# A change to a kernel

A Trainium2 kernel in raw Bass. Each change is traced through the code before it is run; then its result is given, and at the end why.

## The inputs

The reference program's inputs, by name, type and shape:

~~~text
x: float32 [3125, 256]
src: int32 [53125]
dst: int32 [53125]
edge_attr_10: float32 [53125, 10]
edge_attr_4: float32 [53125, 4]
L0_gnn_Wq: float32 [256, 256]
L0_gnn_bq: float32 [256]
L0_gnn_Wk: float32 [256, 256]
L0_gnn_bk: float32 [256]
L0_gnn_Wv: float32 [256, 256]
L0_gnn_bv: float32 [256]
L0_gnn_Ws: float32 [256, 256]
L0_gnn_bs: float32 [256]
L0_mix_Wqkv: float32 [1536, 256]
L0_mix_Wout: float32 [256, 512]
L0_mix_bout: float32 [256]
L0_ffn_gate_w: float32 [256, 8]
L0_ffn_gate_b: float32 [8]
L0_ffn_w1: float32 [8, 256, 1024]
L0_ffn_b1: float32 [8, 1024]
L0_ffn_w2: float32 [8, 1024, 256]
L0_ffn_b2: float32 [8, 256]
L1_gnn_w_00_0: float32 [64, 64]
L1_gnn_w_11_0: float32 [64, 64]
L1_gnn_w_01_1: float32 [64, 64]
L1_gnn_w_10_1: float32 [64, 64]
L1_gnn_fc_w1: float32 [10, 64]
L1_gnn_fc_w2: float32 [64, 1]
L1_mix_Wq: float32 [256, 256]
L1_mix_bq: float32 [256]
L1_mix_Wk: float32 [256, 256]
L1_mix_bk: float32 [256]
L1_mix_Wv: float32 [256, 256]
L1_mix_bv: float32 [256]
L1_mix_Wfc: float32 [256, 256]
L1_mix_bfc: float32 [256]
L1_ffn_W_gat: float32 [256, 16]
L1_ffn_att_src: float32 [4, 4]
L1_ffn_att_dst: float32 [4, 4]
L1_ffn_b_gat: float32 [16]
L1_ffn_ln_gamma: float32 [16]
L1_ffn_ln_beta: float32 [16]
L1_ffn_W1: float32 [4, 256, 512]
L1_ffn_b1: float32 [4, 512]
L1_ffn_W2: float32 [4, 512, 256]
L1_ffn_b2: float32 [4, 256]
L1_ffn_edge_index: int32 [2, 32768]
~~~

## The kernel

This version passes the check below. Parts that the changes do not touch are left out, as marked.

~~~python
import itertools
from contextlib import ExitStack
import concourse.bass as bass
from concourse import mybir
from concourse.bass import ds
F32 = mybir.dt.float32
I32 = mybir.dt.int32
BF = mybir.dt.bfloat16
ALU = mybir.AluOpType
ACT = mybir.ActivationFunctionType
AX = mybir.AxisListType
P = 128
N = 3125
D = 256
NB = (N + P - 1) // P
NPAD = NB * P
LAST = N - (NB - 1) * P
KC = D // P
# ... lines 19 to 33 left out
NH = NB + 1
H2 = 4
assert T1 % U == 0 and T2 % U == 0
B5 = 5
# ... lines 38 to 40 left out
CAP = -(-5 * N // (4 * NE))
SLOTS = NE * CAP
NX = 4
# ... lines 44 to 46 left out
class Chain:
    def __init__(self, eng, sem, base=0):
        self.eng, self.sem, self.base, self.n = eng, sem, base, 0
    def link(self, ins):
        self.n += 1
        ins.then_inc(self.sem, 1)
        self.eng.wait_ge(self.sem, self.base + self.n)
# ... lines 54 to 61 left out
    def sb(self, name, shape, dt=F32):
        return self.stack.enter_context(self.nc.sbuf_tensor(name, shape, dt))
    def ps(self, name, shape, dt=F32):
        return self.stack.enter_context(self.nc.psum_tensor(name, shape, dt))
    def sem(self, name):
        sem = self.nc.alloc_semaphore(name)
        Scope.used.append(sem)
        return sem
# ... lines 70 to 74 left out
def wide(ap, shape):
    return ap.to_broadcast(shape)
# ... lines 77 to 139 left out
        self.link = s.sb(name + "link", [P, 2, groups])
# ... lines 141 to 147 left out
        self.turned = [s.ps(name + f"turned{j}", [P, 512]) for j in range(2)]
        self.wide_end = self.turned[0]
        self.block_dram = nc.dram_tensor(name + "block_of_step", [groups * P], I32, kind="Internal").ap()
        self.flagged, self.blocked, self.loaded, self.cmp_done, self.spread, self.ready, self.got, self.chain, self.flipped, self.bdone = (
            s.sem(name + x) for x in ("flagged", "blocked", "loaded", "cmp_done", "spread", "ready", "got", "chain", "flipped", "bdone"))
# ... lines 153 to 224 left out
        c.link(v.scalar_tensor_tensor(out=cut[:, 5], in0=cut[:, 2], scalar=float(P), in1=cut[:, 4],
                                      op0=ALU.mult, op1=ALU.add))
# ... lines 227 to 246 left out
        c.link(v.scalar_tensor_tensor(out=flags[:, :, :], in0=tmp[:, :, :], scalar=RESET, in1=valid[:, :, :],
                                      op0=ALU.mult, op1=ALU.mult))
# ... lines 249 to 287 left out
        bank = [s.ps(name + f"bank{j}", [P, 4, P]) for j in range(min(J, 8))]
        assert J <= 4
        run = ExpertPass(nc, k, s, name + "x_", x1, xnT)
        chain, turned, masked, summed, across, carried, back, final, expd, gone = (
            s.sem(name + q) for q in ("chain", "turned", "masked", "summed", "across", "carried", "back", "final", "expd", "gone"))
# ... lines 293 to 397 left out
        self.noted, self.chain, self.inverse, self.rooted = (s.sem(name + q) for q in ("noted", "chain", "inverse", "rooted"))
# ... lines 399 to 404 left out
        parts, t, chain, inverse, rooted = self.parts, self.t, self.chain, self.inverse, self.rooted
# ... lines 406 to 475 left out
        bank = [s.ps(f"turn_bank{j}", [P, 512]) for j in range(8)]
        turned, kept = s.sem("turned"), s.sem("kept")
# ... lines 478 to 500 left out
def normed_block(nc, k, act, b, slot, sem):
    nc.scalar.activation(slot, k.X[:, ds(b, 1), :].rearrange("p b d -> p (b d)"), ACT.Identity,
                         bias=k.shift[:, ds(b, 1)], scale=k.rstd[:, ds(b, 1)]).then_inc(sem, 1)
AT_COUNT, AT_CUTS, AT_MARK = 1, 5, 11
def project0(nc, k, pj, q_parts, kv_tab, pairs, e):
    PER = 5
    LASTT = NB // B5 - 1
    with Scope(nc) as s:
        xn = s.sb("p0_xn", [P, B5, D])
        bias = s.sb("p0_bias", [P, 3 * D])
        xT = s.sb("p0_xT", [P, B5, KC, P])
# ... lines 512 to 519 left out
        ps_t = s.ps("p0_t", [P, KC, P])
# ... lines 521 to 524 left out
        normed, turned, kept, ab_done, ab_used, m_done, squared, k_kept, heads, chain, zeroed, centred, dotted = (
# ... lines 526 to 529 left out
        spread, biased = s.sem("p0_spread"), s.sem("p0_biased")
# ... lines 531 to 533 left out
        with nc.Block(no_gpsimd_drain=True) as block:
            @block.scalar
            def _(act):
                act.sem_inc(k_kept, 1)
                def norm(b, j):
                    act.wait_ge(turned, b + 1)
                    normed_block(nc, k, act, b, xn[:, j, :], normed)
                def turn(i, last=False):
                    for j in range(B5):
                        b = i * B5 + j
                        if not (last and j == B5 - 1):
                            norm(b + 1, (j + 1) % B5)
                        act.wait_ge(m_done, b + 1)
                        nc.scalar.activation(sq[:, :, :], ps_m[:, :, :], ACT.Square).then_inc(squared, 1)
                        nc.scalar.activation(kv[:, j, 0:K8, :], ps_m[:, 0:K8, :], ACT.Copy).then_inc(k_kept, 1)
                        act.wait_ge(inverse, b + 1)
                        nc.scalar.activation(st[:, 2, 0:K8], st[:, 1, 0:K8], ACT.Sqrt).then_inc(rooted, 1)
# ... lines 551 to 575 left out
                    def link(n, ins):
                        ins.then_inc(split, 1)
                        pool.wait_ge(split, i * (5 * B5) + (n + 1))
# ... lines 579 to 590 left out
            def _(pe):
                def turned_block(b, j):
                    pe.wait_ge(normed, b + 1)
                    pe.wait_ge(kept, b + 1)
                    for c in range(KC):
                        ins = nc.tensor.transpose(ps_t[:, c, :], xn[:, j, c * P:(c + 1) * P], k.ident[:, :])
                    ins.then_inc(turned, 1)
# ... lines 598 to 603 left out
                def turn(i, last=False):
                    for j in range(B5):
                        b = i * B5 + j
                        pe.wait_ge(kept, b + 2)
                        pe.wait_ge(ab_used, b + 1)
                        for ps, lo, n in ((ps_a, 0, 512), (ps_b, 512, 256)):
                            for c in range(KC):
                                ins = nc.tensor.matmul(ps[:, 0:n], xT[:, j, c, :], pj.Wqkv[:, c, lo:lo + n],
                                                       start=(c == 0), stop=(c == KC - 1))
                        ins.then_inc(ab_done, 1)
                        if not (last and j == B5 - 1):
                            turned_block(b + 1, (j + 1) % B5)
                        pe.wait_ge(k_kept, b + 1)
                        pe.wait_ge(heads, b + 1)
                        for n in range(2):
                            for c in range(KC):
                                ins = nc.tensor.matmul(ps_m[:, 8 * n:8 * n + 8, :].rearrange("p h d -> p (h d)"), xT[:, j, c, :],
                                                       pj.mix_kvT[:, c, n * 512:(n + 1) * 512], start=(c == 0), stop=(c == KC - 1))
                        ins.then_inc(m_done, 1)
                        product((j - 1) % B5)
                        if b == AT_COUNT + 2:
                            steps.widen(pe)
                        if b == AT_MARK + 5:
                            steps.flip(pe)
# ... lines 628 to 644 left out
            def _(dve):
# ... lines 646 to 661 left out
                def keep(b, j):
                    dve.wait_ge(turned, b + B5 + 1)
                    v.tensor_copy(xT[:, j], ps_t[:, :, :]).then_inc(kept, 1)
                def turn(i, first=False, last=False):
                    c = Chain(dve, chain, i * (PER * B5))
                    for j in range(B5):
                        b = i * B5 + j
                        if not first:
                            dve.wait_ge(out[j], i * 16)
                        dve.wait_ge(parted, b + 1)
                        dve.wait_ge(ab_done, b + 1)
                        v.tensor_tensor(qkv[:, j, 0:512], ps_a[:, :], bias[:, 0:512], ALU.add)
                        v.tensor_tensor(qkv[:, j, 512:768], ps_b[:, 0:D], bias[:, 512:768], ALU.add).then_inc(ab_used, 1)
                        if not (last and j == B5 - 1):
                            keep(b + 1, (j + 1) % B5)
                        dve.wait_ge(squared, b + 1)
                        c.link(v.tensor_reduce(st[:, 0], sq[:, :, :], AX.X, ALU.add))
                        c.link(v.tensor_scalar(st[:, 0], st[:, 0], 1.0 / DH, EPS, ALU.mult, ALU.add))
                        c.link(v.reciprocal(st[:, 1], st[:, 0]))
                        c.link(v.tensor_tensor(st[:, 1, 0:K8], st[:, 1, 0:K8], st[:, 1, K8:MH], ALU.mult))
                        dve.sem_inc(inverse, 1)
                        dve.wait_ge(rooted, b + 1)
                        c.link(v.tensor_tensor(kv[:, j, K8:MH, :], ps_m[:, K8:MH, :], wide(st[:, 2, 0:K8].unsqueeze(2), [P, K8, DH]), ALU.mult))
                        dve.sem_inc(heads, 1)
                        if b == AT_COUNT:
                            steps.count(dve)
                        if b == AT_CUTS:
                            steps.cuts_begin(dve)
                        if b == AT_CUTS + 1:
                            steps.cuts_end(dve)
                        if b == AT_MARK:
                            steps.mark_rows(dve)
                        if b == AT_MARK + 1:
                            steps.mark_valid(dve)
                        if b == AT_MARK + 2:
                            steps.mark_flags(dve, 0)
                        if b == AT_MARK + 3:
                            steps.mark_flags(dve, 1)
                        if b == AT_MARK + 6:
                            steps.settle_rows(dve)
                        if b == AT_MARK + 7:
                            steps.settle_holes(dve)
                    assert c.n == PER * B5
# ... lines 705 to 717 left out
def mixer_matrix0(nc, k, pj):
    with Scope(nc) as s:
        ps = [s.ps(f"g0_{q}", [P, 512]) for q in range(6)]
        t = s.sb("g0_t", [P, 4, D])
        ready, done = s.sem("g0_ready"), s.sem("g0_done")
# ... lines 723 to 757 left out
def attention(nc, k, e, q_parts, kv_tab, acc):
# ... lines 759 to 764 left out
    with Scope(nc) as s:
# ... lines 766 to 771 left out
        nothing = s.sb("at_nothing", [P, W], BF)
# ... lines 773 to 776 left out
        link = s.sb("at_link", [H1, 2, 2, B16])
# ... lines 778 to 788 left out
        ps_t = s.ps("at_t", [P, 512])
# ... lines 790 to 806 left out
        with nc.Block(no_gpsimd_drain=True) as block:
# ... lines 808 to 841 left out
            def _(act):
# ... lines 843 to 856 left out
                def first(j):
# ... lines 858 to 862 left out
                    a(first_hot[:, j % 2:j % 2 + 1], hot_n[:, 4 * j % NHOT, 0:1], ACT.Copy).then_inc(firsted, 1)
# ... lines 864 to 910 left out
            def _(pe):
# ... lines 912 to 957 left out
                for j in range(batches + 1):
# ... lines 959 to 970 left out
                    if j < batches:
                        pe.wait_ge(scored, j + 1)
                        pe.wait_ge(diffed, j)
                        nc.tensor.transpose(by_row, score[:, j % 2].rearrange("p t h -> p (t h)"), k.ident[:, :]).then_inc(turned, 1)
                    if j < batches:
# ... lines 976 to 981 left out
                        nc.tensor.matmul(entering, k.head_row[:, :], ends[:, j % 2, :], start=True, stop=True).then_inc(spread, 1)
                        fetch(at + 11)
                        pe.wait_ge(maxed, j + 1)
                        nc.tensor.transpose(by_max, bwd, k.ident[:, :]).then_inc(returned, 1)
# ... lines 986 to 989 left out
            def _(dve):
# ... lines 991 to 1006 left out
                def reduce(S, x):
# ... lines 1008 to 1011 left out
                    v.tensor_reduce(score[:, hh // 4 % 2, x * Q4:(x + 1) * Q4, :],
                                    kv[:, slot(hh), 0:D].rearrange("p u (h d) -> p u h d", d=HD), AX.X, ALU.add).then_inc(reduced, 1)
# ... lines 1014 to 1030 left out
                def rescale(j):
# ... lines 1032 to 1039 left out
                    row = acc[:, ds(b, 1), D:W].rearrange("p a h -> p (a h)")
# ... lines 1041 to 1051 left out
                for j in range(batches + 1):
# ... lines 1053 to 1093 left out
                    if not last:
# ... lines 1095 to 1100 left out
                        dve.sem_inc(linked, 1)
                        multiply(at + 9)
                        dve.wait_ge(spread, j + 1)
                        c.link(v.tensor_tensor(pick[:, :, :], entering.rearrange("p (a t) -> p a t", t=18)[:, :, 0:B16],
                                               wide(k.step_mask[:, :].unsqueeze(1), [P, 2, B16]), ALU.mult))
                        c.link(v.tensor_reduce(enter[:, :], pick[:, :, :], AX.X, ALU.add))
# ... lines 1107 to 1114 left out
                        if j:
                            dve.wait_ge(faded, j)
                            v.scalar_tensor_tensor(out=fade_diag[:, :], in0=wide(fade[:, h:h + 1], [H1, H1]), scalar=-1.0,
                                                   in1=k.ident[0:H1, 0:H1], op0=ALU.add, op1=ALU.mult).then_inc(squared, 1)
                dve.wait_ge(added, duos)
def combine0(nc, k, acc, stats):
    with Scope(nc) as s:
        xn = s.sb("c0_xn", [P, B5, D])
        bias = s.sb("c0_bias", [P, D])
        spread, ready, biased = (s.sem("c0_" + q) for q in ("spread", "ready", "biased"))
        xT = s.sb("c0_xT", [P, B5, KC, P])
        rd = s.sb("c0_rd", [P, NB, H1])
        ps_t = [s.ps(f"c0_t{j}", [P, 512]) for j in range(2)]
        ps_o = [s.ps(f"c0_o{j}", [P, 512]) for j in range(B5)]
        normed, turned, kept, done, chain = (s.sem("c0_" + q) for q in ("normed", "turned", "kept", "done", "chain"))
        HD = D // H1
# ... lines 1131 to 1140 stand in the diff
                for b in range(NB):
                    pool.wait_ge(normed, b + 1)
                    xb = k.X[:, b, :]
                    nc.gpsimd.tensor_tensor(xb, xb, bias[:, :], ALU.add).then_inc(biased, 1)
            @block.tensor
            def _(pe):
                def turned_block(b, j):
                    pe.wait_ge(normed, b + 1)
                    pe.wait_ge(kept, b + (2 if j == 0 else 1))
                    for c in range(KC):
                        ins = nc.tensor.transpose(ps_t[j % 2][:, c * P:(c + 1) * P], xn[:, j, c * P:(c + 1) * P], k.ident[:, :])
                    ins.then_inc(turned, 1)
                def turn(i, last=False):
                    for j in range(B5):
                        b = i * B5 + j
# ... lines 1156 to 1161 stand in the diff
                nc.tensor.matmul(ps_o[0][:, 0:D], k.ones[0:1, :], k.bias_s[:, 0:D], start=True, stop=True).then_inc(spread, 1)
                pe.sem_inc(turned, B5)
                pe.wait_ge(ready, 1)
                turned_block(0, 0)
                for i in range(0, NB // B5 - 1):
                    turn(i)
                turn(NB // B5 - 1, last=True)
            @block.vector
            def _(dve):
# ... lines 1171 to 1191 stand in the diff
                        dve.wait_ge(done, b + 1)
# ... lines 1193 to 1202 stand in the diff
        FC = FE // P
        self.nc, self.a = nc, a
        self.space = s.sb("x0_space", [P, 28, U, P], BF)
        flat = self.space[:, :, :, :].rearrange("p i u d -> p (i u d)").bitcast(F32)
        self.w1 = flat[:, 0:2 * KC * FE].rearrange("p (j c f) -> p j c f", j=2, c=KC)
        self.w2 = flat[:, 2 * KC * FE:2 * KC * FE + 2 * FC * D].rearrange("p (j c f) -> p j c f", j=2, c=FC)
        self.b1 = s.sb("x0_b1", [P, 2, FC])
        self.got = [s.sem(f"x0_got{j}") for j in range(2)]
    def load(self, sp, e):
        self.load1(sp, e)
        self.load2(sp, e)
    def load1(self, sp, e):
        a, j = self.a, e % 2
        sp.dma_start(self.w1[:, j], a["L0_ffn_w1"][e].rearrange("(c p) f -> p c f", p=P)).then_inc(self.got[j], 16)
        sp.dma_start(self.b1[:, j], a["L0_ffn_b1"][e].rearrange("(c p) -> p c", p=P), allow_slow_non_contiguous=True).then_inc(self.got[j], 16)
# ... lines 1218 to 1220 left out
def experts0(nc, k, a, x0, buf, out_buf, pairs, pair, place_i):
# ... lines 1222 to 1224 left out
    with Scope(nc) as s:
        b2 = s.sb("x0_b2", [P, 2, D])
        rows = s.sb("x0_rows", [P, 2, len(TC), D])
        xT = s.sb("x0_xT", [P, 2, KC, CAP])
        hid = s.sb("x0_hid", [P, FC, CAP])
        y = s.sb("x0_y", [P, 2, len(TC), D])
        ps_t = [s.ps(f"x0_t{c}", [P, 512]) for c in range(KC)]
        ps_h = [s.ps(f"x0_h{j}", [P, 512]) for j in range(2)]
        ps_y = [s.ps(f"x0_y{j}", [P, 512]) for j in range(2)]
        turned, kept, h_done, h_kept, y_done, y_kept, used = (
            s.sem("x0_" + q) for q in ("turned", "kept", "h_done", "h_kept", "y_done", "y_kept", "used"))
# ... lines 1236 to 1238 left out
        with nc.Block(no_gpsimd_drain=True) as block:
            @block.sync
            def _(sp):
                for i in range(0, NE // 2):
                    for j in range(2):
                        e = i * 2 + j
                        sp.wait_ge(used, e + 1)
                        for c, (o, n) in enumerate(TC):
                            sp.dma_start(rows[0:n, j, c, :], buf[ds(e * CAP + o, n), :]).then_inc(got[j], 16)
# ... lines 1248 to 1251 left out
                        sp.dma_start(b2[:, j, :], wide(a["L0_ffn_b2"][ds(e, 1), :], [P, D])).then_inc(got[j], 16)
# ... lines 1253 to 1265 left out
            def _(pe):
                pe.sem_inc(used, 2)
                def turn_rows(i, e, j):
                    pe.wait_ge(got[j], i * (16 * NL) + 16 * NL)
                    pe.wait_ge(kept, e + 1)
                    for c in range(KC):
                        for q, (o, n) in enumerate(TC):
                            ins = nc.tensor.transpose(ps_t[c][:, o:o + n], rows[0:n, j, q, c * P:(c + 1) * P], k.ident[0:n, 0:n])
                    ins.then_inc(turned, 1)
                def expert(i, j, last=False):
                    e = i * 2 + j
                    pe.wait_ge(kept, e + 2)
                    for f in range(FC):
                        pe.wait_ge(h_kept, e * FC + (f + 1))
                        for c in range(KC):
                            ins = nc.tensor.matmul(ps_h[f % 2][:, 0:CAP], w1[:, j, c, f * P:(f + 1) * P], xT[:, j, c, :],
# ... lines 1282 to 1293 left out
                    pe.sem_inc(used, 1)
# ... lines 1295 to 1301 left out
            def _(act):
                act.sem_inc(h_kept, 2)
                for i in range(0, NE // 2):
                    for j in range(2):
                        e = i * 2 + j
                        for f in range(FC):
                            act.wait_ge(h_done, e * FC + (f + 1))
                            nc.scalar.activation(hid[:, f, :], ps_h[f % 2][:, 0:CAP], ACT.Relu, bias=b1[:, j, f:f + 1]).then_inc(h_kept, 1)
                        act.wait_ge(y_kept, e * len(TC) + (2 + len(TC)))
                        for q, (o, n) in enumerate(TC):
                            act.dma_start(out_buf[ds(e * CAP + o, n), :], y[0:n, j, q, :]).then_inc(out[j], 16)
# ... lines 1313 to 1315 left out
            def _(dve):
                v = nc.vector
                dve.sem_inc(kept, 1)
                dve.sem_inc(y_kept, 2)
                def keep(e, j):
                    dve.wait_ge(turned, e + 1)
                    v.tensor_copy(xT[:, j, 0, :], ps_t[0][:, 0:CAP])
                    v.tensor_copy(xT[:, j, 1, :], ps_t[1][:, 0:CAP]).then_inc(kept, 1)
                def turn(i, first=False, last=False):
                    for j in range(2):
                        e = i * 2 + j
                        if not (last and j == 1):
                            keep(e + 1, 1 - j)
                        if not first:
                            dve.wait_ge(out[j], i * (16 * len(TC)))
                        for q, (o, n) in enumerate(TC):
                            dve.wait_ge(y_done, e * len(TC) + (q + 1))
                            v.tensor_tensor(y[0:n, j, q, :], ps_y[q % 2][0:n, 0:D], b2[0:n, j, :], ALU.add).then_inc(y_kept, 1)
# ... lines 1334 to 1338 left out
def return0(nc, k, out_buf, slot_i, factor, ef, angular, stats, pairs, pair, place_i, x0):
    with Scope(nc) as s:
# ... lines 1341 to 1344 left out
        chain, cleared, added = s.sem("re_chain"), s.sem("re_cleared"), s.sem("re_added")
        got = [s.sem(f"re_got{g}") for g in range(NB // B5)]
        hidden = [ef.h, x0.w2[:, 0].rearrange("p c f -> p (c f)").rearrange("p (t q) -> p t q", q=ef.Q)]
        ps_h, ps_r = ef.banks(s, "re_ef")
# ... lines 1349 to 1403 left out
def sort_and_route(nc, k, edge_index, pairs, pair, place_i, buf, slot_i, factor, ef, x0):
# ... lines 1405 to 1409 left out
    with Scope(nc) as s:
# ... lines 1411 to 1430 left out
        last = s.sb("so_last", [P, NH, 2 * U])
# ... lines 1432 to 1440 left out
        xn, xT = spare[:, 0:2], spare[:, 2:4].rearrange("p x (c t) -> p x c t", t=P)
# ... lines 1442 to 1444 left out
        S = [P, NB, NE]
# ... lines 1446 to 1454 left out
        ps_t = [s.ps(f"so_t{q}", [P, U // 2, P]) for q in range(2)]
        ps_g = [s.ps(f"so_g{h}", [P, 512]) for h in range(2)]
        ps_c = [ps_s[h].rearrange("p u d -> p (u d)")[:, 0:U * NH] for h in range(2)]
        ps_b = ps_t[0].rearrange("p u d -> p (u d)")[:, 0:2 * NH].rearrange("p (a n) -> p a n", a=2)
        got, iotas, chain, cleared, high, hot, counted, kept, tabled, summed, based = (
            s.sem("so_" + q) for q in ("got", "iotas", "chain", "cleared", "high", "hot", "counted", "kept", "tabled", "summed", "based"))
        turned, lowered, alike, ordered, begun, rounded, split, found, picked, ended, placed = (
            s.sem("so_" + q) for q in ("turned", "lowered", "alike", "ordered", "begun", "rounded", "split", "found", "picked", "ended",
                                       "placed"))
        sought, reduced = (s.sem("so_" + q) for q in ("sought", "reduced"))
        normed, turned_x, kept_x, done, taken, spread = (
            s.sem("r0_" + q) for q in ("normed", "turned", "kept", "done", "taken", "spread"))
        asked, exped, chosen, ranked, routed, zeroed, emptied, ready = (
            s.sem("r0_" + q) for q in ("asked", "exped", "chosen", "ranked", "routed", "zeroed", "emptied", "ready"))
# ... lines 1469 to 1472 left out
        with nc.Block(no_gpsimd_drain=True) as block:
            @block.sync
            def _(sp):
# ... lines 1476 to 1493 left out
                for load, first in ((x0.load1, 2 * LENT), (x0.load2, 2 * LENT + 2 * per)):
                    for e in range(2):
                        sp.wait_ge(turned, 2 * (first + (e + 1) * per))
                        load(sp, e)
            @block.gpsimd
            def _(pool):
# ... lines 1500 to 1510 left out
                for i in range(turns):
                    if i < NB:
                        n = P if i < NB - 1 else LAST
                        pool.wait_ge(ready, i + 1)
# ... lines 1515 to 1527 left out
            def _(pe):
                def turn_block(b):
                    pe.wait_ge(normed, b + 1)
# ... lines 1531 to 1535 left out
                def score_block(b):
                    pe.wait_ge(kept_x, b + 1)
                    if b >= 2:
                        pe.wait_ge(taken, b - 1)
                    for x in range(KC):
                        ins = nc.tensor.matmul(ps_g[b % 2][:, 0:NE], xT[:, b % 2, x, :], k.gate[:, x, :], start=(x == 0), stop=(x == KC - 1))
                    ins.then_inc(done, 1)
                nc.tensor.matmul(ps_g[0][:, 0:NE], k.ones[0:1, :], k.gate_b[:, :], start=True, stop=True).then_inc(spread, 1)
                pe.wait_ge(spread, 2)
# ... lines 1545 to 1781 left out
        self.first, self.turns = first, last - first
# ... lines 1783 to 1820 left out
        self.zeroed, self.got_w, self.hid, self.acted, self.radial, self.taken, self.turned_in = (
            s.sem("ef_" + q) for q in ("zeroed", "got_w", "hid", "acted", "radial", "taken", "turned_in"))
# ... lines 1823 to 1892 left out
def gram1(nc, k, x_tab, sums, e, ef, angular, factor, acc, pairs, pair, place_i):
    with Scope(nc) as s:
        xn = s.sb("g1_xn", [P, B5, D + 1])
# ... lines 1896 to 1901 left out
        bank = [s.ps(f"ef_bank{g}", [P, 4, P]) for g in range(G1)]
        by_step, made, faced, copied, emptied = (s.sem("ef_" + q) for q in ("by_step", "made", "faced", "copied", "emptied"))
        normed, used, zeroed, done, moved = (s.sem("g1_" + q) for q in ("normed", "used", "zeroed", "done", "moved"))
# ... lines 1905 to 1907 left out
        with nc.Block(no_gpsimd_drain=True) as block:
# ... lines 1909 to 1923 left out
            def _(sp):
                for i in range(0, NB // B5):
                    for j in range(B5):
                        sp.wait_ge(laid, i * B5 + j + 1)
                        sp.dma_start(x_tab[ds((i * B5 + j) * P, P), :], xp[:, j, :]).then_inc(out[j], 16)
# ... lines 1929 to 1931 left out
            def _(pe):
                pe.sem_inc(used, B5)
# ... lines 1934 to 1936 left out
                for i in range(0, NB // B5):
                    for j in range(B5):
                        pe.wait_ge(normed, i * B5 + j + 1)
# ... lines 1940 to 1949 left out
                pe.sem_inc(done, 1)
# ... lines 1951 to 1955 left out
            def _(dve):
                v = nc.vector
                v.memset(zero[:, :], 0.0).then_inc(zeroed, 1)
                v.memset(xn[:, :, D:D + 1], 1.0).then_inc(zeroed, 1)
                def lay(b):
                    j = b % B5
                    dve.wait_ge(normed, b + 1)
# ... lines 1963 to 1965 left out
                    v.tensor_copy(xp[:, j, 64:D].rearrange("p (m i) -> p m i", m=3),
                                  xn[:, j, 64:D].rearrange("p (i m) -> p m i", m=3)).then_inc(laid, 1)
# ... lines 1968 to 1982 left out
                dve.wait_ge(done, 1)
# ... lines 1984 to 1991 left out
def mixer_matrix1(nc, k, sums, G, g_bias, pairs, pair, place_i):
    HD = 32
    with Scope(nc) as s:
# ... lines 1995 to 2001 left out
        step, ready = s.sem("m1x_step"), s.sem("m1x_ready")
# ... lines 2003 to 2005 left out
        with nc.Block(no_gpsimd_drain=True) as block:
# ... lines 2007 to 2010 left out
            def _(pe):
# ... lines 2012 to 2018 left out
                nc.tensor.matmul(ps[2][0:1, 0:D], n_row[:, :], bv, start=False, stop=True).then_inc(ready, 1)
# ... lines 2020 to 2026 left out
                ins.then_inc(ready, 1)
# ... lines 2028 to 2030 left out
                ins.then_inc(ready, 1)
# ... lines 2032 to 2037 left out
                nc.tensor.matmul(ps[2][0:1, 0:D], k.ones[0:1, 0:1], bfc, start=False, stop=True).then_inc(ready, 1)
            @block.vector
            def _(dve):
# ... lines 2041 to 2046 left out
                dve.wait_ge(ready, 1)
# ... lines 2048 to 2050 left out
                dve.wait_ge(ready, 2)
# ... lines 2052 to 2054 left out
                dve.wait_ge(ready, 3)
                v.tensor_copy(t[:, 0, :], ps[0][:, 0:D])
                v.tensor_copy(t[:, 1, :], ps[1][:, 0:D]).then_inc(step, 1)
                dve.wait_ge(ready, 4)
# ... lines 2059 to 2076 left out
        kept = s.sem("cv_kept")
        freed, built, chain, summed, added, scaled = (s.sem("cv_" + q) for q in ("freed", "built", "chain", "summed", "added", "scaled"))
# ... lines 2079 to 2165 left out
def combine1(nc, k, a, acc, G, g_bias, e2, pairs2, stats):
    M = 64
    with Scope(nc) as s:
        xn = s.sb("c1_xn", [P, B5, D])
        bias = s.sb("c1_bias", [P, D])
        spread, ready, biased = (s.sem("c1_" + q) for q in ("spread", "ready", "biased"))
        ac = s.sb("c1_ac", [P, B5, 512])
        xT = s.sb("c1_xT", [P, B5, KC, P])
# ... lines 2174 to 2176 left out
        ps_t, ps_a, ps_o = ([s.ps(f"c1_{q}{j}", [P, 512]) for j in range(2)] for q in "tao")
        got, cleared, wready, normed, turned, kept, done, chain = (
            s.sem("c1_" + q) for q in ("got", "cleared", "wready", "normed", "turned", "kept", "done", "chain"))
        st = Steps(nc, s, k, "s2_", pairs2, C2, G2, e2)
        names = ("L1_gnn_w_00_0", "L1_gnn_w_10_1", "L1_gnn_w_01_1", "L1_gnn_w_11_0")
        with nc.Block(no_gpsimd_drain=True) as block:
# ... lines 2183 to 2199 left out
            def _(pool):
                pool.wait_ge(ready, 1)
                for b in range(NB):
                    pool.wait_ge(normed, b + 1)
                    xb = k.X[:, b, :]
# ... lines 2205 to 2208 left out
            def _(pe):
                def turned_block(b, j):
                    pe.wait_ge(normed, b + 1)
                    pe.wait_ge(kept, b + (2 if j == 0 else 1))
                    for c in range(KC):
                        nc.tensor.transpose(ps_t[j % 2][:, c * P:(c + 1) * P], xn[:, j, c * P:(c + 1) * P], k.ident[:, :])
                    for c in range(4):
                        ins = nc.tensor.transpose(ps_a[j % 2][:, c * P:(c + 1) * P], ac[:, j, c * P:(c + 1) * P], k.ident[:, :])
                    ins.then_inc(turned, 1)
                def turn(i, last=False):
                    for j in range(B5):
                        b = i * B5 + j
                        if not (last and j == B5 - 1):
                            turned_block(b + 1, (j + 1) % B5)
                        pe.wait_ge(kept, b + 3)
                        pe.wait_ge(chain, b + (2 if j == 0 else 1))
                        for c in range(KC):
                            nc.tensor.matmul(ps_o[j % 2][:, 0:D], xT[:, j, c, :], G[:, c, :], start=(c == 0), stop=False)
                        for c in range(4):
                            ins = nc.tensor.matmul(ps_o[j % 2][:, 0:D], aT[:, j, c, :], w[:, c, :], start=False, stop=(c == 3))
                        ins.then_inc(done, 1)
                nc.tensor.matmul(ps_o[0][:, 0:D], k.ones[0:1, :], g_bias[:, :], start=True, stop=True).then_inc(spread, 1)
                pe.sem_inc(turned, B5)
                pe.wait_ge(ready, 1)
                pe.wait_ge(wready, 1)
                turned_block(0, 0)
                turn(0)
                st.widen(pe)
                turn(1)
                turn(2)
                turn(3)
                st.flip(pe)
                turn(4, last=True)
            @block.vector
            def _(dve):
# ... lines 2244 to 2257 left out
                dve.wait_ge(spread, 1)
                v.tensor_copy(bias[:, :], ps_o[0][:, 0:D]).then_inc(ready, 1)
                dve.sem_inc(kept, 2)
                dve.sem_inc(chain, 2)
                def keep(b, j):
                    dve.wait_ge(turned, b + B5 + 1)
                    v.tensor_copy(xT[:, j], ps_t[j % 2][:, 0:D].rearrange("p (c t) -> p c t", t=P))
                    v.tensor_copy(aT[:, j], ps_a[j % 2][:, :].rearrange("p (c t) -> p c t", t=P)).then_inc(kept, 1)
                def turn(i, last=False):
                    for j in range(B5):
                        b = i * B5 + j
                        xb = k.X[:, ds(b, 1), :].rearrange("p a d -> p (a d)")
                        if not (last and j == B5 - 1):
                            keep(b + 1, (j + 1) % B5)
                        dve.wait_ge(biased, b + 1)
                        dve.wait_ge(done, b + 1)
                        v.tensor_tensor(xb, xb, ps_o[j % 2][:, 0:D], ALU.add).then_inc(chain, 1)
                        if b:
                            dve.wait_ge(chain, b + 2)
                            stats.block(b - 1)
                keep(0, 0)
                st.count(dve)
                turn(0)
                turn(1)
                st.cuts(dve)
                turn(2)
                turn(3)
                st.mark(dve)
                turn(4, last=True)
                st.settle(dve)
                dve.wait_ge(chain, NB + 2)
                stats.block(NB - 1)
                stats.end(dve)
GW = 16 + H2
# ... lines 2292 to 2380 stand in the diff
                    c.link(v.tensor_copy(d_parts[:, :, n + 1, :], as_dst[:, :, :]))
SOFT, SUMS = 2, 3
LATE = SOFT + SUMS
EARLY = NB - LATE
class Experts1:
    def __init__(self, nc, s, a):
        self.nc, self.a = nc, a
        self.w1 = s.sb("x1_w1", [P, NX, KC, FX])
        self.w2 = s.sb("x1_w2", [P, NX, FX // P, D])
        self.b1 = s.sb("x1_b1", [P, NX, FX // P])
        self.b2 = s.sb("x1_b2", [P, NX, D])
        self.late = s.sb("x1_late", [P, LATE, NX, D])
        self.got = s.sem("x1_got")
        self.loads = 16 * (2 * NX + 2)
# ... lines 2395 to 2402 left out
class ExpertPass:
    def __init__(self, nc, k, s, name, x1, xnT):
        self.nc, self.k, self.x1, self.xnT = nc, k, x1, xnT
        self.hid = s.sb(name + "hid", [P, 2, FX // P, P])
        self.ps_h = [s.ps(name + f"h{j}", [P, 512]) for j in range(2)]
# ... lines 2408 to 2410 left out
    def hidden(self, pe, b, n, e):
        if n * NX + e >= 2:
            pe.wait_ge(self.h_kept, n * NX + e - 1)
        for f in range(FX // P):
            for c in range(KC):
                ins = self.nc.tensor.matmul(self.ps_h[e % 2][:, f * P:(f + 1) * P], self.x1.w1[:, e, c, f * P:(f + 1) * P],
                                            self.xnT[:, c, b * P:(b + 1) * P], start=(c == 0), stop=(c == KC - 1))
# ... lines 2418 to 2436 left out
    def activate(self, act, n, e):
# ... lines 2438 to 2440 left out
        for f in range(FX // P):
            ins = self.nc.scalar.activation(self.hid[:, e % 2, f, :], self.ps_h[e % 2][:, f * P:(f + 1) * P], ACT.Gelu,
                                            bias=self.x1.b1[:, e, f:f + 1])
        ins.then_inc(self.h_kept, 1)
    def keep(self, dve, n, e, to):
        dve.wait_ge(self.y_done, n * NX + e + 1)
        self.nc.vector.tensor_tensor(to, self.ps_y[e % 2][:, 0:D], self.x1.b2[:, e, :], ALU.add).then_inc(self.y_taken, 1)
def gate_scores(nc, k, e, h_tab, d_parts, rows, score, x1, xnT, y_tab):
    turns = T2 // U
    RT = 4
    with Scope(nc) as s:
        hg = s.sb("gs_h", [P, RT, U, GW])
        rel_row = s.sb("gs_rel_row", [1, 2, U * P], BF)
        hot = s.sb("gs_hot", [P, 2, U * P], BF)
        t = s.sb("gs_t", [P, U, H2])
        as_dst = s.sb("gs_as_dst", [P, U, H2])
# ... lines 2457 to 2459 left out
        run = ExpertPass(nc, k, s, "gs_x_", x1, xnT)
        stored = [s.sem(f"gs_stored{h}") for h in range(2)]
        freed, spread, hotted, asked, chain, took = (
            s.sem("gs_" + q) for q in ("freed", "spread", "hotted", "asked", "chain", "took"))
# ... lines 2464 to 2468 left out
        with nc.Block(no_gpsimd_drain=True) as block:
# ... lines 2470 to 2497 left out
            def _(sp):
                for i in range(turns):
                    if i >= 2:
                        sp.wait_ge(spread, i - 1)
# ... lines 2502 to 2504 left out
            def _(pe):
                pe.wait_ge(x1.got, x1.loads)
                def spread_row(i):
# ... lines 2508 to 2514 left out
                    ins.then_inc(spread, 1)
# ... lines 2516 to 2532 left out
            def _(dve):
                v = nc.vector
                def mark(i):
                    if i >= turns:
                        return
                    dve.wait_ge(spread, i + 1)
# ... lines 2539 to 2541 left out
                def add(i):
# ... lines 2543 to 2547 left out
                    v.tensor_reduce(as_dst[:, :, :], ps_d[i % 2][:, 0:U * 3 * H2].rearrange("p (u n h) -> p u h n", n=3, h=H2), AX.X, ALU.add).then_inc(chain, 1)
                    dve.wait_ge(chain, i * 3 + 1)
                    v.tensor_tensor(t[:, :, :], hg[:, g, :, 16:GW], as_dst[:, :, :], ALU.add).then_inc(chain, 1)
# ... lines 2551 to 2555 left out
                def keep(n, e):
                    if n >= 2 and e == 0:
                        dve.wait_ge(stored[n % 2], 16 * (n // 2))
                    run.keep(dve, n, e, y[:, n % 2, e, :])
# ... lines 2560 to 2575 left out
def gate_sums(nc, k, e, rows, weight, acc, x1, xnT):
# ... lines 2577 to 2583 left out
    PER = SUMS * 8 / turns
# ... lines 2585 to 2587 left out
    with Scope(nc) as s:
# ... lines 2589 to 2593 left out
        zeroed, cut, left, built, summed, kept, chain = (
            s.sem("gu_" + q) for q in ("zeroed", "cut", "left", "built", "summed", "kept", "chain"))
        def units(i):
            return range(round(PER * i), round(PER * (i + 1)))
        with nc.Block(no_gpsimd_drain=True) as block:
            @block.tensor
            def _(pe):
# ... lines 2601 to 2603 left out
                done = 0
# ... lines 2605 to 2622 left out
            def _(act):
                def slice_off(c, n):
# ... lines 2625 to 2628 left out
                    nc.scalar.activation(part[:, c % 2, :, n, 16:W], weight[:, c * CS:(c + 1) * CS, :], ACT.Copy).then_inc(cut, 1)
# ... lines 2630 to 2637 left out
            def _(dve):
# ... lines 2639 to 2641 left out
                def weigh(c):
                    at = slice(c * CS, (c + 1) * CS)
                    r = rows[:, at, :].rearrange("p t (g d) -> p t g d", d=NX)
                    v.tensor_tensor(r, r, wide(weight[:, at, :].unsqueeze(3), [P, CS, H2, NX]), ALU.mult).then_inc(left, 1)
# ... lines 2646 to 2690 left out
        chain, ask, ans = s.sem("tt_chain"), s.sem("tt_ask"), s.sem("tt_ans")
# ... lines 2692 to 2744 left out
def experts1(nc, k, x1, y, back, y_tab, gates, out):
    order = list(range(EARLY, NB)) + list(range(EARLY))
    by_pe = [x for x in range(NB) if x % 2 == 1]
    done = list(itertools.accumulate(1 if x in by_pe else NX for x in range(NB)))
    DR = 3
    with Scope(nc) as s:
# ... lines 2751 to 2755 left out
        with nc.Block(no_gpsimd_drain=True) as block:
            @block.sync
            def _(sp):
                for x, b in enumerate(order):
                    sp.wait_ge(added, done[x])
# ... lines 2761 to 2804 left out
        self.ident = s.sb("ident", [P, P])
# ... lines 2806 to 2819 left out
        self.X = s.sb("X", [P, NB, D])
# ... lines 2821 to 2829 left out
        self.gat_w = s.sb("gat_w", [P, KC, 16])
# ... lines 2831 to 2848 left out
            self.link_tab = s.nc.dram_tensor(name + "link", [2, groups * P], F32, kind="Internal").ap()
# ... lines 2850 to 2859 left out
def program(nc, a, out):
    with Scope(nc) as s:
# ... lines 2862 to 2867 left out
        h_tab = dram("h_tab", [NPAD, GW])
# ... lines 2869 to 2871 left out
        with Scope(nc) as g:
# ... lines 2873 to 2921 left out
            xnT = g.sb("xnT", [P, KC, NPAD])
            row_cols = g.sb("row_cols", [P, 80])
# ... lines 2924 to 2974 left out
~~~

## The check

Each version is built for the chip and then run in the instruction-level simulator with its race detector on. The run must end, and the outputs must be finite and agree with the reference within bounds. A version can fail by a data race, a semaphore race, a deadlock, NaN or inf, wrong values, a read of memory that it has not written, or a refusal by the build. The simulator fills memory that was never written with NaN and refuses most reads of bytes that still belong to an earlier tile.

## Change 1, to the kernel above

~~~diff
--- before.py
+++ after.py
@@ -1131,10 +1131,18 @@
         with nc.Block(no_gpsimd_drain=True) as block:
             @block.scalar
             def _(act):
-                for i in range(0, NB // B5):
-                    for j in range(B5):
-                        act.wait_ge(turned, i * B5 + j + 1)
-                        normed_block(nc, k, act, i * B5 + j, xn[:, j, :], normed)
+                act.sem_inc(kept, 2)
+                def norm(b):
+                    if b < NB:
+                        act.wait_ge(turned, b + 1)
+                        normed_block(nc, k, act, b, xn[:, b % B5, :], normed)
+                norm(0)
+                for b in range(NB):
+                    norm(b + 1)
+                    act.wait_ge(turned, b + B5 + 1)
+                    if b >= B5:
+                        act.wait_ge(done, b - B5 + 1)
+                    nc.scalar.activation(xT[:, b % B5], ps_t[b % B5 % 2][:, 0:D].rearrange("p (c t) -> p c t", t=P), ACT.Copy).then_inc(kept, 1)
             @block.gpsimd
             def _(pool):
                 pool.wait_ge(ready, 1)
@@ -1156,6 +1164,8 @@
                         if not (last and j == B5 - 1):
                             turned_block(b + 1, (j + 1) % B5)
                         pe.wait_ge(kept, b + 3)
+                        if b >= B5:
+                            pe.wait_ge(chain, 2 + 3 * (b - B5 + 1))
                         for c in range(KC):
                             ins = nc.tensor.matmul(ps_o[j][:, 0:D], xT[:, j, c, :], k.Ws[:, c, :], start=(c == 0), stop=(c == KC - 1))
                         ins.then_inc(done, 1)
@@ -1171,21 +1181,15 @@
                 v = nc.vector
                 dve.wait_ge(spread, 1)
                 v.tensor_copy(bias[:, :], ps_o[0][:, 0:D]).then_inc(ready, 1)
-                dve.sem_inc(kept, 2)
                 c = Chain(dve, chain)
                 c.link(v.tensor_scalar(rd[:, :, :], acc[:, 0:NB, D:D + H1], 1e-30, None, ALU.max))
                 c.link(v.reciprocal(rd[:, :, :], rd[:, :, :]))
-                def keep(b, j):
-                    dve.wait_ge(turned, b + B5 + 1)
-                    v.tensor_copy(xT[:, j], ps_t[j % 2][:, 0:D].rearrange("p (c t) -> p c t", t=P)).then_inc(kept, 1)
-                def turn(i, last=False):
+                def turn(i):
                     c = Chain(dve, chain, i * (3 * B5) + 2)
                     for j in range(B5):
                         b = i * B5 + j
                         xb = k.X[:, ds(b, 1), :].rearrange("p a d -> p (a d)")
                         ab = acc[:, ds(b, 1), 0:D].rearrange("p a (g d) -> p (a g) d", d=HD)
-                        if not (last and j == B5 - 1):
-                            keep(b + 1, (j + 1) % B5)
                         c.link(v.tensor_tensor(ab, ab, wide(rd[:, ds(b, 1), :].rearrange("p a g -> p (a g)").unsqueeze(2), [P, H1, HD]), ALU.mult))
                         dve.wait_ge(biased, b + 1)
                         c.link(v.tensor_tensor(xb, xb, acc[:, ds(b, 1), 0:D].rearrange("p a d -> p (a d)"), ALU.add))
@@ -1193,10 +1197,8 @@
                         c.link(v.tensor_tensor(xb, xb, ps_o[j][:, 0:D], ALU.add))
                         stats.block(b)
                     assert c.n == 3 * B5
-                keep(0, 0)
-                for i in range(0, NB // B5 - 1):
+                for i in range(0, NB // B5):
                     turn(i)
-                turn(NB // B5 - 1, last=True)
                 stats.end(dve)
 class Experts0:
     def __init__(self, nc, s, a):
@@ -2292,89 +2294,86 @@
 def gate_rows(nc, k, h_tab, d_parts, xnT, row_cols, x1):
     with Scope(nc) as s:
         xn = s.sb("gr_xn", [P, B5, D])
-        xT = s.sb("gr_xT", [P, B5, KC, P])
-        h = s.sb("gr_h", [P, B5, GW + H2])
+        w = s.sb("gr_w", [P, KC, GW + H2])
+        h = s.sb("gr_h", [P, B5, GW])
         as_dst = s.sb("gr_as_dst", [P, NB, H2])
-        pr = s.sb("gr_pr", [P, 2, 16])
+        pr = s.sb("gr_pr", [P, 2, KC, 16])
         ps_t = [s.ps(f"gr_t{j}", [P, 512]) for j in range(2)]
         ps_h = [s.ps(f"gr_ps_h{j}", [P, 512]) for j in range(B5)]
         ps_c = s.ps("gr_c", [P, 80])
-        normed, turned, kept, done, ready, chain, spread = (
-            s.sem("gr_" + q) for q in ("normed", "turned", "kept", "done", "ready", "chain", "spread"))
+        normed, turned, kept, done, ready, taken, chain, spread = (
+            s.sem("gr_" + q) for q in ("normed", "turned", "kept", "done", "ready", "taken", "chain", "spread"))
         out = [s.sem(f"gr_out{j}") for j in range(B5)]
-        PER = 4
         with nc.Block(no_gpsimd_drain=True) as block:
             @block.scalar
             def _(act):
-                for i in range(0, NB // B5):
-                    for j in range(B5):
-                        act.wait_ge(turned, i * B5 + j + 1)
-                        normed_block(nc, k, act, i * B5 + j, xn[:, j, :], normed)
+                def norm(b):
+                    if b < NB:
+                        act.wait_ge(turned, b + 1)
+                        normed_block(nc, k, act, b, xn[:, b % B5, :], normed)
+                norm(0)
+                for b in range(NB):
+                    norm(b + 1)
+                    act.wait_ge(turned, b + B5 + 1)
+                    nc.scalar.activation(xnT[:, :, b * P:(b + 1) * P], ps_t[b % 2][:, 0:D].rearrange("p (c t) -> p c t", t=P),
+                                         ACT.Copy).then_inc(kept, 1)
             @block.sync
             def _(sp):
                 for i in range(0, NB // B5):
                     for j in range(B5):
                         sp.wait_ge(ready, i * B5 + j + 1)
-                        sp.dma_start(h_tab[ds((i * B5 + j) * P, P), :], h[:, j, 0:GW]).then_inc(out[j], 16)
+                        sp.dma_start(h_tab[ds((i * B5 + j) * P, P), :], h[:, j, :]).then_inc(out[j], 16)
                     x1.load(sp, i)
                 for j in range(B5):
                     sp.wait_ge(out[j], 16 * (NB // B5))
             @block.tensor
             def _(pe):
                 nc.tensor.matmul(ps_c[:, :], k.ones[0:1, :], k.gat_rows[:, :], start=True, stop=True).then_inc(spread, 1)
-                def turned_block(b, j):
+                def turned_block(b):
+                    if b >= NB:
+                        return
                     pe.wait_ge(normed, b + 1)
-                    pe.wait_ge(kept, 2 * b + (4 if j == 0 else 2))
+                    if b >= 2:
+                        pe.wait_ge(kept, b - 1)
                     for c in range(KC):
-                        ins = nc.tensor.transpose(ps_t[j % 2][:, c * P:(c + 1) * P], xn[:, j, c * P:(c + 1) * P], k.ident[:, :])
+                        ins = nc.tensor.transpose(ps_t[b % 2][:, c * P:(c + 1) * P], xn[:, b % B5, c * P:(c + 1) * P], k.ident[:, :])
                     ins.then_inc(turned, 1)
-                def turn(i, last=False):
-                    for j in range(B5):
-                        b = i * B5 + j
-                        if not (last and j == B5 - 1):
-                            turned_block(b + 1, (j + 1) % B5)
-                        pe.wait_ge(kept, 2 * b + 5)
-                        for c in range(KC):
-                            ins = nc.tensor.matmul(ps_h[j][:, 0:16], xT[:, j, c, :], k.gat_w[:, c, :], start=(c == 0), stop=(c == KC - 1))
-                        ins.then_inc(done, 1)
                 pe.sem_inc(turned, B5)
-                turned_block(0, 0)
-                for i in range(0, NB // B5 - 1):
-                    turn(i)
-                turn(NB // B5 - 1, last=True)
+                turned_block(0)
+                turned_block(1)
+                for b in range(NB):
+                    turned_block(b + 2)
+                    pe.wait_ge(kept, b + 1)
+                    if b == 0:
+                        pe.wait_ge(chain, 4)
+                    if b >= B5:
+                        pe.wait_ge(taken, b - B5 + 1)
+                    for c in range(KC):
+                        ins = nc.tensor.matmul(ps_h[b % B5][:, 0:GW + H2], xnT[:, c, b * P:(b + 1) * P], w[:, c, :], start=(c == 0),
+                                               stop=(c == KC - 1))
+                    ins.then_inc(done, 1)
             @block.vector
             def _(dve):
                 v = nc.vector
-                dve.sem_inc(kept, 4)
+                c = Chain(dve, chain)
                 dve.wait_ge(spread, 1)
-                v.tensor_copy(row_cols[:, :], ps_c[:, :]).then_inc(chain, 1)
-                dve.wait_ge(chain, 1)
-                def keep(b, j):
-                    dve.wait_ge(turned, b + B5 + 1)
-                    v.tensor_copy(xT[:, j], ps_t[j % 2][:, 0:D].rearrange("p (c t) -> p c t", t=P)).then_inc(kept, 1)
-                    v.tensor_copy(xnT[:, :, ds(b * P, P)], ps_t[j % 2][:, 0:D].rearrange("p (c t) -> p c t", t=P)).then_inc(kept, 1)
-                def turn(i, first=False, last=False):
-                    c = Chain(dve, chain, i * (PER * B5) + 1)
-                    for j in range(B5):
-                        b = i * B5 + j
-                        if not (last and j == B5 - 1):
-                            keep(b + 1, (j + 1) % B5)
-                        if not first:
-                            dve.wait_ge(out[j], i * 16)
-                        dve.wait_ge(done, b + 1)
-                        c.link(v.tensor_copy(h[:, j, 0:16], ps_h[j][:, 0:16]))
-                        v.tensor_tensor(pr[:, 0], h[:, j, 0:16], row_cols[:, 0:16], ALU.mult)
-                        c.link(v.tensor_tensor(pr[:, 1], h[:, j, 0:16], row_cols[:, 16:32], ALU.mult))
-                        c.link(v.tensor_reduce(h[:, j, 16:24], pr[:, :, :].rearrange("p a (h e) -> p (a h) e", e=NX), AX.X, ALU.add))
-                        dve.sem_inc(ready, 1)
-                        c.link(v.tensor_copy(as_dst[:, ds(b, 1), :].rearrange("p a h -> p (a h)"), h[:, j, GW:GW + H2]))
-                    assert c.n == PER * B5
-                keep(0, 0)
-                turn(0, first=True)
-                for i in range(1, NB // B5 - 1):
-                    turn(i)
-                turn(NB // B5 - 1, last=True)
-                c = Chain(dve, chain, NB * PER + 1)
+                c.link(v.tensor_copy(row_cols[:, :], ps_c[:, :]))
+                v.tensor_copy(w[:, :, 0:16], k.gat_w[:, :, :])
+                for x in range(2):
+                    ins = v.tensor_tensor(pr[:, x], k.gat_w[:, :, :], wide(row_cols[:, x * 16:(x + 1) * 16].unsqueeze(1), [P, KC, 16]), ALU.mult)
+                c.link(ins)
+                for x in range(2):
+                    ins = v.tensor_reduce(w[:, :, 16 + x * H2:16 + (x + 1) * H2], pr[:, x].rearrange("p c (h e) -> p c h e", e=NX), AX.X, ALU.add)
+                    ins.then_inc(chain, 1)
+                c.n += 2
+                for b in range(NB):
+                    j = b % B5
+                    if b >= B5:
+                        dve.wait_ge(out[j], b // B5 * 16)
+                    dve.wait_ge(done, b + 1)
+                    v.tensor_copy(h[:, j, :], ps_h[j][:, 0:GW]).then_inc(ready, 1)
+                    v.tensor_copy(as_dst[:, b, :], ps_h[j][:, GW:GW + H2]).then_inc(taken, 1)
+                dve.wait_ge(taken, NB)
                 c.link(v.tensor_copy(d_parts[:, :, 0, :], as_dst[:, :, :]))
                 for n in range(2):
                     c.link(v.tensor_tensor(as_dst[:, :, :], as_dst[:, :, :], d_parts[:, :, n, :], ALU.subtract))
~~~

### Trace

**Step 1. Diff in order.**
- combine0, scalar: `act.sem_inc(kept, 2)`, `norm`, and the copy of `ps_t` into `xT` now on ScalarE, with waits on `turned` and `done`.
- combine0, tensor: a new wait on `chain` before matmuls with b >= 5 (`ps_o[j]` reuse).
- combine0, vector: `keep` and its `kept` increments removed; the loop is uniform.
- gate_rows buffers: `xT` gone, `w` [P,2,24] new, `h` narrowed to [P,5,20], `pr` now [P,2,2,16], semaphore `taken` new.
- gate_rows, scalar: norm, then a copy of `ps_t[b % 2]` into `xnT`. Sync: stores the whole `h[:, j, :]`.
- gate_rows, tensor: transposes run two blocks ahead; matmul reads `xnT` and `w`, 24 columns.
- gate_rows, vector: builds `w`, then two PSUM copies per block.

**Step 2. combine0, start-up.** Can the first transposes start? PE adds 5 to `turned` and waits `ready` 1, which DVE gives after reading `ps_o[0]`. ACT passes `turned` >= 1 in `norm(0)`. `turned_block(0,0)` needs `kept` >= 2, given by ACT's `sem_inc`. ACT at b=0 issues `norm(1)` (`turned` >= 2, already 5), then waits `turned` >= 6, which is block 0's transpose. PE `turned_block(1,1)` needs `normed` 2 and `kept` 2. Matmul 0 needs `kept` 3, the first copy. It starts.

**Step 3. combine0, `ps_t` reuse.** The bank is j % 2, so blocks 4 and 5 both use bank 0. `turned_block(5,0)` waits `kept` >= 7 = 2 + 5 copies, so block 4 has been read. Block 6 (j=1) waits `kept` >= 7, and bank 1 was last used by block 3, whose copy brings 6. ACT's copy of block 4 needs `turned` 10, reached by transpose 4, and `norm(5)` was issued before it. There is no cycle, and PE never writes the bank ACT is reading.

**Step 4. combine0, `xn` and `xT` reuse.** `norm(5)` overwrites slot 0 after `turned` >= 6, block 0's transpose. The copy at b=5 writes `xT[:, 0]` after `done` >= 1, matmul 0. At b=24 it needs `done` 20, matmul 19, which PE issued earlier. Both slots are covered.

**Step 5. combine0, `ps_o` reuse without DVE's `keep`.** Removing `keep` removes the indirect tie that kept PE from running ahead of DVE. The replacement is `pe.wait_ge(chain, 2 + 3 * (b - B5 + 1))`. DVE's chain stands at 2 after `rd`; block 0's three links bring 5; matmul 5 waits for 5. Block 19 brings 62, and matmul 24 waits 2+60=62. The third link is the reader of `ps_o[j]`, so the value is exact. DVE block b-5 needs `done` b-4 and `biased` b-4, both behind earlier work only. That closes the overwrite.

**Step 6. combine0, X and statistics.** Does DVE write X before ACT reads it? DVE still waits `biased` b+1, Pool waits `normed` b+1, and that increment rides on the activation. `stats.end` follows `done` 25, hence all norms. The bodies of `stats` are left out, but the calls keep their places after the linked add.

**Step 7. gate_rows, PSUM and shapes.** Banks: `ps_t` 2, `ps_h` 5, `ps_c` 1, eight in all, unchanged. `w` adds 192 bytes per partition and `xT` frees 5120. GW = 16+4 = 20, so GW+H2 = 24, matching `w` and the matmul output width. The ACT copy reads PSUM and writes fp32 SBUF with [P,2,128] on both sides; the Trainium skill's ScalarE page has every table set carrying copy and identity, so alternation adds no missing function.

**Step 8. gate_rows, building `w`.** Link 1 is `row_cols`, waited before the products. Copying `k.gat_w` touches columns 0:16 only. The two products write `pr[:, 0]` and `pr[:, 1]`; only the second is linked. Is the first visible to the reduces? The Trainium skill's VectorE page warns of a same-engine stale read without a semaphore or an intervening operation, but calls the queue strict FIFO; here the second product intervenes and its completion is awaited. The reduces bring `chain` to 4, and PE waits 4 once, at b=0, before any read of `w`. The unlinked copy of columns 0:16 precedes a linked, awaited DVE instruction, so it has drained too. `c.n += 2` sets n=4, making the later link wait for 5, consistent.

**Step 9. Algebra.** The old columns 16:24 were sums over e of h[4h+e]·row[4h+e]. Since h = xn·gat_w, this equals xn times the sum of gat_w[:,4h+e]·row[4h+e]. The reduce over e=4 fills 16:20 for x=0 and 20:24 for x=1, the same order as `(a h)`. Both contraction halves c are present. Only rounding changes.

**Step 10. gate_rows, transposes.** PE issues blocks 0 and 1 with no `kept` wait, on separate fresh banks. `turned_block(2)` needs `normed` 3 and `kept` 1. ACT copies block 0 (`turned` 6), giving `kept` 1, then issues `norm(2)` without needing block 2. In the middle, block 12 needs `kept` 11, block 10 copied out of bank 0. Blocks 25 and 26 return early on PE, and `norm(25)` is skipped. At b=24 ACT waits `turned` 29 +1 = 30 = 5+25 transposes, which is reached. `norm(b+1)` waits `turned` b+2, freeing `xn` of block b-4. No deadlock appears.

**Step 11. gate_rows, matmul and outputs.** Matmul b waits `kept` b+1, so its 128 columns of `xnT` are written; no slot is reused there. `ps_h[0]` at b=5 waits `taken` 1, the increment on the second reader, with the first reader ahead of it on DVE. Could the `h` copy still be reading then? VectorE is strict FIFO and both copies read the same bank back to back, so the increment on the second covers the first; one increment on the second of two copies is also used by `t[:, 0, :]`, `t[:, 1, :]` with one `step`. The earlier reader is behind the increment.

**Step 12. Stores and tail.** DVE at b=5 waits `out[0]` >= 16, and at b=24 `out[4]` >= 64, four stores done. Each `out[j]` has one store in flight, since the next needs DVE's rewrite. SP waits `ready` b+1, carried by the `h` copy. `dve.wait_ge(taken, NB)` orders all `as_dst` writes before the `d_parts` copy. No semaphore made in gate_rows has two unordered incrementers: the next `chain` increment comes after `taken` 25, well behind PE's wait for 4.

**Step 13. Weighing.** No printed line leads to a failure. The riskiest new access is PE's overwrite of `ps_o[j]` once DVE no longer paces it, closed by the `chain` wait of 5 at b=5; next is the read of `w`, closed by `pe.wait_ge(chain, 4)`. The forecast is a pass.

Verdict before the run: it passes the check (chance of passing: 89 in 100).

### Result

The version passed the check. It also gave the right result on a Trainium2 chip.

## Why change 1 passed

A near version failed with a data race:

~~~text
PsumBankConflict: PSUM bank conflict (core 0): PE WRITE(c0_o0) and the earlier DVE READ(c0_o0) both use PSUM bank 2, partitions 0-31, and nothing orders them: the earlier instruction is DVE instruction #1439 and engine PE is only synchronized with DVE instructions through #1434.
Prior Instruction I-26521 : DVE TensorTensor wait:S[c0_done]>=1 out=[dt.float32@X_set:[[6400, 128], [1, 256]]] in=[dt.float32@X_set:[[6400, 128], [1, 256]], dt.float32@c0_o0_set:[[512, 128], [1, 256]]] op=AluOpType.add  update:S[c0_chain]++1
[cut]
~~~

From that version to this one:

~~~diff
--- before.py
+++ after.py
@@ -1165,4 +1165,6 @@
                             turned_block(b + 1, (j + 1) % B5)
                         pe.wait_ge(kept, b + 3)
+                        if b >= B5:
+                            pe.wait_ge(chain, 2 + 3 * (b - B5 + 1))
                         for c in range(KC):
                             ins = nc.tensor.matmul(ps_o[j][:, 0:D], xT[:, j, c, :], k.Ws[:, c, :], start=(c == 0), stop=(c == KC - 1))
~~~

The weak place is the reuse of `ps_o[j]` in combine0. Before the change, DVE made the `xT` copies itself. `keep(b + 1, ...)` stood in DVE's queue behind the adds of earlier blocks, so PE's wait on `kept` also kept PE close behind DVE. With the copies on ScalarE, `kept` says nothing about DVE. ScalarE's waits on `turned` and `done` concern only PE, so PE could reach block 5 and write `ps_o[0]` while DVE still had block 0's add to do.

The line that prevents this is `pe.wait_ge(chain, 2 + 3 * (b - B5 + 1))`. The two `rd` links bring `chain` to 2, and each block adds three. Block 0's third link, the add that reads `ps_o[0]`, brings 5, and matmul 5 waits for 5. Block 19 brings 62, and matmul 24 waits for 62.

The near version lacks exactly this wait. Its message names PE's write of `c0_o0` against the DVE add with `wait:S[c0_done]>=1` and `update:S[c0_chain]++1`, which is block 0's third link. PE was synchronized only through DVE #1434, short of #1439.

The rule comes from the message and from the Trainium skill's PSUM page: two engines must not be in one bank and quadrant at once, so the accesses need a semaphore. A chip run of the near version is not run.

The trace in hindsight. Step 5 decided it. It saw that removing `keep` removed PE's indirect tie to DVE, and it recounted the new wait at 5 and 62. The near version's conflict on `c0_o0` confirms that this was the real risk. Steps 2 to 4 hold on recount: `kept` 7 before transpose 5, `turned` 10 for block 4's copy, and `done` 20 at block 24.

For one fact in step 8, the strict FIFO queue, the pages to name are the TensorE and PSUM pages.

Step 6 rested partly on the left-out bodies of `stats`. The pass settles that doubt for the simulator, and the correct chip output agrees with it.

To carry over. When a copy moves from one engine to another, check which PSUM reuse its semaphore also ordered through the old engine's queue. Then count that the replacement wait reaches the increment of the bank's last reader.
